# A change to a kernel

A Trainium2 kernel in raw Bass. Each change is traced through the code before it is run; then its result is given, and at the end why.

## The inputs

The reference program's inputs, by name, type and shape:

~~~text
x: float32 [16, 112, 256]
ctx_1024: float32 [16, 375, 256]
g_xattn: float32 [2]
g_ffn: float32 [2]
L0_xattn_ln_gamma: float32 [256]
L0_xattn_ln_beta: float32 [256]
L0_xattn_w_q: float32 [256, 1024]
L0_xattn_w_kv: float32 [256, 2048]
L0_xattn_w_out: float32 [1024, 256]
L0_xattn_b_out: float32 [256]
L0_xattn_gate: float32 [1]
L0_ffn_w_freq_real: float32 [256, 256]
L0_ffn_w_freq_imag: float32 [256, 256]
L0_ffn_bias: float32 [256]
L1_xattn_Wq: float32 [256, 256]
L1_xattn_bq: float32 [256]
L1_xattn_Wk: float32 [256, 256]
L1_xattn_bk: float32 [256]
L1_xattn_Wv: float32 [256, 256]
L1_xattn_bv: float32 [256]
L1_ffn_scale: float32 [256]
L1_ffn_gate_w: float32 [16, 256]
L1_ffn_gate_b: float32 [16]
L1_ffn_mlp1_w: float32 [16, 512, 256]
L1_ffn_mlp1_b: float32 [16, 512]
L1_ffn_mlp2_w: float32 [16, 256, 256]
L1_ffn_mlp2_b: float32 [16, 256]
~~~

## The kernel

This version passes the check below. Parts that the changes do not touch are left out, as marked.

~~~python
from contextlib import ExitStack
import numpy as np
import concourse.bass as bass
from concourse import mybir
F32 = mybir.dt.float32
F32R = mybir.dt.float32r
I32 = mybir.dt.int32
ALU = mybir.AluOpType
ACT = mybir.ActivationFunctionType
AX = mybir.AxisListType
B, TQ, D = 16, 112, 256
SK = 375
KT = D // 128
NH, DH = 16, 64
NP = NH // 2
INNER = NH * DH
KEYT, NKEY = 125, 3
SKE = SK + 1
NE, TOPK = 16, 4
HID = 256
# ... lines 21 to 25 left out
PLACE, WEIGHT = range(2)
PLACES = B * TQ * TOPK
PLANNED = (B - 3, B - 1)
SURE = [((b + 1) * TQ * TOPK - NE * (TILE - 1) + TILE - 1) // TILE for b in PLANNED]
N_A = SURE[0]
N_B = PLACES // TILE - N_A
N_P = NE
AB_WIDTH = 40
TILES = N_A + N_B + N_P
TILE_A, TILE_B, TILE_P = 0, N_A, N_A + N_B
B_FIRST = 4
ORDER = (list(range(N_A + B_FIRST)) + [TILE_P + n for n in range(N_P)] + [TILE_B + n for n in range(B_FIRST, N_B)])
# ... lines 38 to 44 stand in the diff
S_AT = {at: n for n, at in ON_S.items()}
TILE_SLOTS = [at for at in range(22, 48) for _ in range(1 + int(at % 3 == 0))]
TILE_SLOTS += [48, 49, 50] + [at for at in range(51, 56) for _ in range(2)]
SLOT_TILES = {at: [k for k, a in enumerate(TILE_SLOTS) if a == at] for at in TILE_SLOTS}
EPS = 1e-5
ALPHA, LIMIT = 1.702, 7.0
class Event:
    def __init__(self, handle, per, unit=1):
        self.handle, self.per, self.unit = handle, per, unit
    def wait_ge(self, eng, step, k, shift=0):
        n = step.off + shift
        fixed = (self.per * n + k) * self.unit
        if step.reg is None:
            if fixed > 0:
                eng.wait_ge(self.handle, fixed)
        else:
            eng.wait_ge(self.handle, step.reg * (self.per * self.unit) + fixed)
    def done(self, ins):
        ins.then_inc(self.handle, self.unit)
class Step:
    def __init__(self, reg, off, par, heads=True, tail=True, load=True):
        self.reg, self.off, self.par = reg, off, par
        self.heads, self.tail, self.load = heads, tail, load
# ... lines 68 to 75 left out
        self.eng, self.semaphore, self.n = eng, semaphore, 0
# ... lines 77 to 79 left out
    def wait_ge(self):
        self.eng.wait_ge(self.semaphore, self.n)
# ... lines 82 to 84 left out
    def wait_ge(self, eng, n):
        if n > 0:
            eng.wait_ge(self.handle, n)
# ... lines 88 to 90 left out
BATCH = [Step(None, b, b % 2) for b in range(B)]
def due(slot, at):
    b, rest = divmod(slot - at, PERIOD)
    return BATCH[b] if rest == 0 and 0 <= b < B else None
def build(nc, x, ctx, g_xattn, g_ffn, ln_gamma, ln_beta, w_q, w_kv, w_out, b_out, gate, w_re, w_im,
# ... lines 96 to 98 left out
    with top:
        def sb(name, shape, dt=F32, scope=top):
            return scope.enter_context(nc.sbuf_tensor(name, shape, dt))
        def sem(name):
            return top.enter_context(nc.semaphore(name))
        def event(name, per, unit=1):
            return Event(sem(name), per, unit)
        ident = sb("ident", [128, 128])
        earlier = sb("earlier", [128, NE, NE])
        ones = sb("ones", [128, 128])
        seen = sb("seen", [TQ, NE])
        b1_r = sb("b1_r", [128, HID], F32R)
        sel = sb("sel", [128, TILES], F32R)
        tile_f = sb("tile_f", [128, 1])
        with ExitStack() as place:
            wkv = [sb(f"wkv{n}", [128, KT, 2 * INNER], F32R, place) for n in range(2)]
        with ExitStack() as place:
            tile_bufs = {name: sb(name, [128, n, w], dt, place) for name, n, w, dt in (
                ("tT_hi", 2, 2 * D, F32R), ("tT_lo", 2, 2 * D, F32R), ("u", 2, D, F32), ("sg", 2, D, F32),
                ("s_f", 2, D, F32), ("ysb", YB, D, F32), ("xg", XB, D, F32),
                ("listed", TILE, 2, F32), ("owner_i", 1, 4 * AB_WIDTH + N_P, I32))}
        arena = sb("arena", [128, 8 * 1024])
        with ExitStack() as place:
# ... lines 122 to 128 stand in the diff
        places = nc.dram_tensor("places", (PLACES + LISTS * TILE, D), F32).ap()
        b1_row = nc.dram_tensor("b1_row", (2 * NE, HID), F32).ap()
        base = nc.dram_tensor("base", (B * TQ, D), F32).ap()
        ld_expert = [sem(f"ld_expert{n}") for n in range(NE)]
        ld_b1 = sem("ld_b1")
        f_sent, f_sent_rows = sem("f_sent"), sem("f_sent_rows")
        def load_expert(eng, n):
            (room, slot), e = ROOMS[n], TURN[n]
            at = room[:, slot * 1024:(slot + 1) * 1024]
            eng.dma_start(at[:, 0:512].rearrange("p (k h) -> p k h", k=HT),
                          mlp1_w[e:e + 1, :, :].rearrange("e (k p two) h -> two p (e k) h", two=2, p=128)[0]
                          ).then_inc(ld_expert[n], 16)
            eng.dma_start(at[:, 512:1024].rearrange("p (k i) -> p k i", k=KT),
                          mlp2_w[e:e + 1, :, :].rearrange("e (k p) i -> p (e k) i", p=128)
                          ).then_inc(ld_expert[n], 16)
        def pair(name):
            return top.enter_context(nc.psum_tensor(name, [128, 2, 512], F32))
        banks = (pair("ps_kv"), pair("ps_s"), pair("ps_pt"), pair("ps_ot"))
        ROOMS = [(stage_w, n) for n in range(4)] + [(arena, n) for n in range(8)] + [(arena, n) for n in range(4)]
        WB = [banks[1][:, n, :] for n in range(2)]
        c_wt, c_whi, c_wlo = Count(sem("c_wt")), Count(sem("c_whi")), Count(sem("c_wlo"))
        def turn_half(eng, n, half, bank):
            room, slot = ROOMS[n]
            at = room[:, slot * 1024 + half * 512:slot * 1024 + (half + 1) * 512]
# ... lines 153 to 168 left out
        def weights_turned(eng, n):
            for half in range(2):
                c_wlo.wait_ge(eng, 2 * S_USE[n] + half - 1)
                c_wt.done(turn_half(eng, n, half, WB[half]))
        def weights_high(eng, n):
            for half in range(2):
                c_wt.wait_ge(eng, 2 * S_USE[n] + half + 1)
                c_whi.done(eng.activation(split_place(n, half, 0), WB[half][:, :], ACT.Copy))
        def weights_low(eng, n):
            for half in range(2):
# ... lines 179 to 190 stand in the diff
            bk1, Wv1, bv1, rms_scale, gate_w, gate_b, mlp2_b, dft, mlp1_b, out):
    scope = ExitStack()
    with scope:
        def t(name, shape, dt=F32):
            return sb(name, shape, dt, scope)
# ... lines 196 to 199 left out
        xnT = t("xnT", [128, KT, TQ])
        ctxT_hi, ctxT_lo, ctx_in = [None] * 2, [None] * 2, [None] * 3
        ctxT_hi[0] = t("ctxT_hi0", [128, KT, SKE], F32R)
# ... lines 203 to 212 stand in the diff
        pT_hi = t("pT_hi", [KEYT, 2, NKEY, TQ], F32R)
        pT_lo = t("pT_lo", [KEYT, 2, NKEY, TQ], F32R)
        wo = t("wo", [128, NP, D])
        with ExitStack() as place:
            base_sb = sb("base_sb", [128, B, D], F32, place)
# ... lines 218 to 222 left out
        wv1 = t("wv1", [128, KT, D])
# ... lines 224 to 246 left out
        b2 = t("b2", [NE, D])
        cols = t("cols", [128, 5, KT])
# ... lines 249 to 253 left out
        before = t("before", [TQ, TQ])
# ... lines 255 to 272 left out
        at = t("at", [TQ, TOPK], I32)
# ... lines 274 to 283 left out
        onehot = t("onehot", [TQ, 2, NE])
        first_i, first_p_i = t("first_i", [TQ, 1], I32), t("first_p_i", [TQ, 1], I32)
        done_i = t("done_i", [TQ, YB], I32)
# ... lines 287 to 293 stand in the diff
        OT = ps_ot[:, 0, :]
        TL = ps_ot[:, 1, :]
        w1, w2 = ([w_e[:, :, n + i, :, :] for i in range(2)] for n in (0, 2))
        xg, tT_hi, tT_lo, u, sg, s_f, ysb, listed = (
            tile_bufs[name] for name in ("xg", "tT_hi", "tT_lo", "u", "sg", "s_f", "ysb", "listed"))
        owner_i = tile_bufs["owner_i"][0:1, 0, :]
        T, H, Y = S, PT, OT
        ld_wkv = [sem(f"ld_wkv{n}") for n in range(4)]
        ld_wq = [sem(f"ld_wq{n}") for n in range(2)]
# ... lines 303 to 308 stand in the diff
        s_wkv = sem("s_wkv")
        s_wkv_lo = [sem(f"s_wkv_lo{n}") for n in range(4)]
        s_su_pe = sem("s_su_pe")
        s_su = sem("s_su")
        s_sel = sem("s_sel")
        s_fill, f_filled, f_spare, f_zero = sem("s_fill"), sem("f_filled"), sem("f_spare"), sem("f_zero")
        s_plan, f_list, f_list_p = sem("s_plan"), [sem(f"f_list{n}") for n in range(2)], sem("f_list_p")
        f_bias, f_base, f_base_in = sem("f_bias"), sem("f_base"), sem("f_base_in")
        f_x = [sem(f"f_x{n}") for n in range(XB)]
        f_z = [sem(f"f_z{n}") for n in range(YB)]
        f_zb = [sem(f"f_zb{n}") for n in range(B)]
        f_out, c_sum = sem("f_out"), Count(sem("c_sum"))
        c_turn, c_hi, c_lo = Count(sem("c_turn")), Count(sem("c_hi")), Count(sem("c_lo"))
        c_h, c_u, c_sg, c_s = (Count(sem(name)) for name in ("c_h", "c_u", "c_sg", "c_s"))
        c_y, c_yb = Count(sem("c_y")), Count(sem("c_yb"))
        c_add = [Count(sem(f"c_add{n}")) for n in range(2)]
        s_ch = sem("s_ch")
        s_ct = sem("s_ct")
        e_x = event("e_x", 1, 16)
        e_ctx = event("e_ctx", 1, 16)
        kv_pe, kv_act, kv_dve = sem("kv_pe"), sem("kv_act"), sem("kv_dve")
# ... lines 330 to 335 stand in the diff
        e_rinv = event("e_rinv", NP)
        e_prob = event("e_prob", NP)
        e_pt_pe = event("e_pt_pe", NP)
        e_pt_hi = event("e_pt_hi", NP)
        e_pt_lo = event("e_pt_lo", NP)
        e_o = event("e_o", NP)
        e_oT = event("e_oT", NP)
        e_xb0 = event("e_xb0", 1)
        e_tl = event("e_tl", 11)
# ... lines 345 to 356 left out
        e_mask = event("e_mask", 1)
        e_seen = event("e_seen", 1)
        e_sent = event("e_sent", 1)
        e_at = event("e_at", 1)
        scale_h = float(DH) ** -0.5
# ... lines 362 to 378 stand in the diff
                    ("n", 0, PLANNED[1], 39), ("o", 0, PLANNED[1], 46), ("p", 0, PLANNED[1], 48),
                    ("l", 0, PLANNED[1], 50)]
        AT_LN, AT_XN, AT_XB0 = -10, -9, 6
        T_EARLY = {20: 0, 28: 6, 29: 7, 30: 8, 32: 9, 33: 10}
        T_LATE = {21: 1, 22: 2, 24: 3, 25: 4, 26: 5}
# ... lines 384 to 390 stand in the diff
        def kv_groups(slot):
            own = [(due(slot, at), kind, n) for kind, n, at in KV_AT]
            own += [(BATCH[b], kind, n) for kind, n, b, at in KV_ONCE if PERIOD * b + at == slot]
            return [use for use in own if use[0]]
        AT_PLAN = {PLANNED[0]: tuple(range(41, 51)), PLANNED[1]: (40, 41, 41, 42, 42, 43, 43, 44, 44, 45)}
        AT_LIST_P, AT_LIST = 46, {PLANNED[0]: 52, PLANNED[1]: 47}
        KV_ORDER = [(kind, n, step.off) for slot in range(FIRST, LAST) for step, kind, n in kv_groups(slot)]
        KV_USE = {use: i for i, use in enumerate(KV_ORDER)}
        KV_HI, KV_LO, ONLY_DVE = [0], [0], "enpol"
# ... lines 400 to 418 stand in the diff
        LISTED = [KV_LO[KV_USE["l", 0, b] + 1] for b in PLANNED]
        LISTED_P = KV_LO[KV_USE["p", 0, PLANNED[1]] + 1]
        OWNED = [KV_LO[KV_USE["o", 0, b] + 1] for b in PLANNED]
        BY_PE = (1, 4, 6, 9, 12)
        ADDS = ([b for b in range(B) if b not in BY_PE], BY_PE)
        def wait_turned(eng, n):
            if n in ON_S:
                c_wt.wait_ge(eng, 2 * S_USE[n] + 2)
            else:
                eng.wait_ge(kv_pe, use_of(BATCH[B - 1], "w", 2 * n + 1) + 1)
# ... lines 429 to 446 left out
        def _(eng):
            def load(dst, src, s):
                eng.dma_start(dst, src).then_inc(s, 16)
            def wide(a):
                return a.rearrange("(k p) n -> p k n", p=128)
            def load_x(b):
                eng.dma_start(x_in[:, b % 2, :], x[b:b + 1, :, :].rearrange("b t d -> t (b d)")
                              ).then_inc(e_x.handle, 16)
            def load_ctx(b):
                eng.dma_start(ctx_in[b % 3][0:KEYT, :, :],
                              ctx[b:b + 1, :, :].rearrange("b (k t) d -> t (b k) d", t=KEYT)
                              ).then_inc(e_ctx.handle, 16)
            def store_base(b):
                eng.wait_ge(kv_dve, KV_LO[use_of(BATCH[b], "e", 0) + 1])
                eng.dma_start(base[b * TQ:(b + 1) * TQ, :], base_row[:, :]).then_inc(f_base, 16)
# ... lines 462 to 470 left out
            load(row_rms[:, :], rms_scale.partition_broadcast(128), ld_vec)
            load(gbrow[:, :], gate_b.partition_broadcast(128), ld_vec)
            for n, c in ((BQ, bq1), (BK, bk1), (RMS, rms_scale)):
                eng.dma_start(cols[:, n, :], c.rearrange("(k p) -> p k", p=128),
                              allow_slow_non_contiguous=True).then_inc(ld_vec, 16)
# ... lines 476 to 522 stand in the diff
            for n in range(12, NE):
                wait_turned(eng, n - 8)
                load_expert(eng, n)
            for n in (10, 11):
                wait_turned(eng, n)
            for k in range(TILES):
# ... lines 529 to 532 left out
                if k in (0, N_A):
                    eng.wait_ge(kv_dve, OWNED[plan_of(k)])
# ... lines 535 to 538 left out
            eng.wait_ge(f_base, 16 * B)
# ... lines 540 to 559 left out
        def _(eng):
# ... lines 561 to 614 left out
            def tail_end(g):
# ... lines 616 to 619 left out
                if tb:
                    e_n3.wait_ge(eng, tb, 1)
                    if tb.off:
                        eng.wait_ge(kv_dve, KV_LO[KV_USE["e", 0, tb.off - 1] + 1])
# ... lines 624 to 628 left out
                if tb:
                    if tb.off:
                        eng.wait_ge(f_sent, 16 * TOPK * tb.off)
                        eng.wait_ge(f_sent_rows, 16 * TOPK * tb.off)
# ... lines 633 to 638 left out
                if tb:
                    eng.wait_ge(kv_dve, KV_LO[use_of(tb, "r", 0) + 1])
                    e_seen.done(eng.tensor_tensor(seen[:, :], seen[:, :], mask[:, :], ALU.add))
                for c in range(TOPK):
                    tb = due(g, AT_SEND[c])
                    if tb:
                        e_at.wait_ge(eng, tb, 1)
                        e_sent.wait_ge(eng, tb, 1)
                        if tb.off == 0 and c == 0:
                            eng.wait_ge(f_filled, 16)
                            eng.wait_ge(f_zero, 16 * NE)
                        eng.indirect_dma_start(
                            entries.rearrange("n (t k) -> (n t) k", k=2),
                            bass.IndirectOffsetOnAxis(at[:, c:c + 1], 0), entry[:, c, :], None
                            ).then_inc(f_sent, 16)
# ... lines 654 to 665 stand in the diff
                if 0 <= j < TILES:
                    n = ORDER[j]
                    eng.wait_ge(kv_dve, listed_by(j))
# ... lines 669 to 671 left out
            def lists(g):
                if g == PERIOD * PLANNED[1] + AT_LIST_P:
                    eng.wait_ge(s_plan, 2)
                    eng.wait_ge(kv_pe, use_of(BATCH[PLANNED[0]], "l", 0) + 1)
                    eng.wait_ge(f_sent, 16 * TOPK * B)
# ... lines 677 to 679 left out
                for which, tb in enumerate(BATCH[b] for b in PLANNED):
                    if g != PERIOD * tb.off + AT_LIST[tb.off]:
                        continue
                    wide = (N_A, N_B)[which]
                    eng.wait_ge(s_plan, (1, 3)[which])
                    if which:
                        eng.wait_ge(kv_pe, use_of(tb, "p", 0) + 1)
                    else:
                        wait_turned(eng, 11)
                    eng.wait_ge(f_sent, 16 * TOPK * (tb.off + 1))
# ... lines 690 to 692 left out
            for g in range(FIRST, LAST):
                if g == AT_BIAS:
                    eng.wait_ge(ld_b1, 32)
                    eng.dma_start(b1_r[0:2 * NE, :], b1_row[:, :]).then_inc(f_bias, 16)
                nx = due(g, AT_LN)
# ... lines 698 to 703 left out
                for p in range(NP):
                    st = due(g, AT_S[p] + 1)
# ... lines 706 to 724 left out
                nx = due(g, AT_XB0)
# ... lines 726 to 731 left out
                for n, turn in ((1, 3), (3, 4)):
                    if g == AT_SPLIT[n]:
                        eng.wait_ge(s_wkv, turn)
                        eng.tensor_tensor(w_kv_part(wkv_lo, n), w_kv_part(w_kv_in, n),
                                          w_kv_part(wkv_hi, n).bitcast(F32), ALU.subtract
                                          ).then_inc(s_wkv_lo[n], 1)
# ... lines 738 to 741 left out
        def _(eng):
# ... lines 743 to 746 left out
            def split(n):
                eng.wait_ge(ld_wkv[n], 16)
                eng.activation(w_kv_part(wkv_hi, n), w_kv_part(w_kv_in, n), ACT.Copy).then_inc(s_wkv, 1)
            def projection(step, kind, n):
# ... lines 751 to 754 left out
                eng.wait_ge(kv_pe, use + 1)
                if kind == "x":
                    for k in range(KT):
                        ins = eng.activation(xnT[:, k, :], bank[:, k * TQ:(k + 1) * TQ], ACT.Identity,
                                             bias=cols[:, BETA, k:k + 1], scale=cols[:, GAMMA, k:k + 1])
# ... lines 760 to 776 stand in the diff
                ins.then_inc(kv_act, 1)
            def exponents(st, p):
                e_max.wait_ge(eng, st, p + 1)
                e_pt_pe.wait_ge(eng, st, p - 1)
                for half in range(2):
# ... lines 782 to 784 left out
            def normed(tb, n):
                e_tl.wait_ge(eng, tb, n + 1)
                e_tl_act.done(eng.activation(nT[:, :, :].rearrange("p k t -> p (k t)"),
                                             TL[:, 0:KT * TQ], ACT.Copy, scale=-0.5))
            def tail(g):
# ... lines 790 to 795 left out
                if tb:
                    e_tl.wait_ge(eng, tb, 7)
# ... lines 798 to 800 left out
                if tb:
                    e_tl.wait_ge(eng, tb, 8)
# ... lines 803 to 816 left out
            def tail_end(g):
# ... lines 818 to 824 left out
                if tb:
                    e_tl.wait_ge(eng, tb, 5)
# ... lines 827 to 830 left out
            def tile(k):
                x, s, own = turns(k)
# ... lines 833 to 840 left out
                if 0 <= j < TILES:
                    n = ORDER[j]
                    eng.wait_ge(kv_dve, listed_by(j))
                    c_y.wait_ge(eng, j + 1)
                    if j >= YB:
                        eng.wait_ge(f_z[j % YB], 16 * (j // YB))
# ... lines 847 to 853 stand in the diff
                    eng.wait_ge(ld_vec, 16 * N_VEC)
                    eng.activation(gt[:, 0:5], gates[:, :], ACT.Tanh).then_inc(s_gates, 1)
                if g == 6:
                    eng.wait_ge(s_rows, 1)
                if g == 20:
                    eng.wait_ge(ld_b1, 32)
                if g in AT_SPLIT:
# ... lines 861 to 867 stand in the diff
                for p in range(NP):
                    st = due(g, AT_O[p] + 1)
                    if st:
                        e_o.wait_ge(eng, st, p + 1)
                        for half in range(2):
                            rows_ = slice(64 * half, 64 * half + 64)
# ... lines 874 to 877 left out
                for p in range(NP):
                    st = due(g, AT_S[p])
                    if st:
                        exponents(st, p)
                    st = due(g, AT_PT[p])
                    if st:
                        e_pt_pe.wait_ge(eng, st, p + 1)
                        e_o.wait_ge(eng, st, p)
# ... lines 886 to 899 left out
            for n, b in enumerate(ADDS[1]):
                c_sum.wait_ge(eng, n + 1)
                c_add[1].done(eng.activation(base_sb[0:TQ, b, :], KV[n % 2][0:TQ, 0:D], ACT.Copy))
# ... lines 903 to 908 stand in the diff
                if n in (0, 1):
                    ins = eng.tensor_copy(stage[:, at:at + KT, :].rearrange("p k n -> p (k n)"), TL[:, :])
                if n == 2:
                    eng.tensor_copy(nT[:, :, :], cols[:, BQ, :].unsqueeze(2).broadcast_to([128, KT, TQ]))
                    ins = eng.tensor_scalar(wqk[:, :, :].rearrange("p k n -> p (k n)"), TL[:, :],
                                            scale_1, None, ALU.mult)
                if n == 3:
                    eng.tensor_scalar(qbk[:, :], TL[:, 0:KT], scale_1, None, ALU.mult)
                    eng.tensor_copy(kbq[:, :], TL[:, KT:2 * KT])
                    for m in range(HT):
                        half = slice(m * 128, (m + 1) * 128)
# ... lines 920 to 924 left out
                    ins = eng.tensor_copy(gwT[:, :, :].rearrange("p k n -> p (k n)"),
                                          TL[:, AT_GW:AT_GW + KT * NE])
                if n in (4, 5):
                    ins = eng.tensor_scalar(stage[:, at:at + KT, :].rearrange("p k n -> p (k n)"),
                                            TL[:, :], 1.0 / D, None, ALU.mult)
                if n == 6:
                    ins = eng.tensor_copy(fmix[:, :, :].rearrange("p k n -> p (k n)"), TL[:, :])
                ins.then_inc(s_su, 1)
            def projection(step, kind, n):
# ... lines 934 to 937 left out
                eng.wait_ge(kv_pe, use + 1)
                if kind not in ONLY_DVE:
                    eng.wait_ge(kv_act, KV_HI[use + 1])
                if kind == "r":
                    ins = eng.tensor_tensor(pos[:, :], bank[0:TQ, 256:256 + NE], region[:, :], ALU.add)
                if kind == "n":
                    ins = eng.tensor_copy(n_e[:, :], bank[0:TQ, 0:NE])
                if kind == "o":
                    which = PLANNED.index(step.off)
                    own = slice((TILE_A, TILE_B)[which], (TILE_B, TILE_P)[which])
# ... lines 948 to 950 left out
                    ins = eng.tensor_copy(owner_i[:, 2 * which * AB_WIDTH:2 * (which + 1) * AB_WIDTH],
                                          bank[0:1, 0:2 * AB_WIDTH])
                if kind == "l":
                    which = PLANNED.index(step.off)
                    own = slice((TILE_A, TILE_B)[which], (TILE_B, TILE_P)[which])
                    wide = (N_A, N_B)[which]
                    eng.tensor_copy(place_i[:, own], bank[:, 0:wide])
                    ins = eng.tensor_copy(weight[:, own], bank[:, wide:2 * wide])
                if kind == "p":
                    eng.tensor_copy(place_i[:, TILE_P:TILES], bank[:, PLACE * N_P:(PLACE + 1) * N_P])
                    ins = eng.tensor_copy(weight[:, TILE_P:TILES], bank[:, WEIGHT * N_P:(WEIGHT + 1) * N_P])
                if kind == "e":
                    e_xb.wait_ge(eng, step, 3)
                    if step.off:
                        eng.wait_ge(f_base, 16 * step.off)
                    ins = eng.tensor_tensor(base_row[:, :], bank[0:TQ, 0:D], xm[:, :], ALU.add)
                if kind == "w":
                    ins = eng.tensor_tensor(split_place(n // 2, n % 2, 1), bank[:, :],
                                            split_place(n // 2, n % 2, 0).bitcast(F32), ALU.subtract)
                if kind == "c":
# ... lines 971 to 984 stand in the diff
                                            v_hi[0:KEYT, n % NKEY, at].bitcast(F32), ALU.subtract)
                ins.then_inc(kv_dve, 1)
            def stats(chain, src, at):
                chain(eng.bn_stats(at[:, 0:6], src))
# ... lines 989 to 996 left out
            def ahead(g):
                nx = due(g, AT_LN)
                if nx:
                    e_x.wait_ge(eng, nx, 1)
# ... lines 1001 to 1003 left out
                nx = due(g, AT_XN)
                if nx:
                    e_rs_h.wait_ge(eng, nx, 1)
# ... lines 1007 to 1233 left out
            for g in range(FIRST, LAST):
# ... lines 1235 to 1255 left out
                for p in range(NP):
# ... lines 1257 to 1261 left out
                    st = due(g, AT_S[p] + 1)
# ... lines 1263 to 1266 left out
                for p in range(NP):
                    st = due(g, AT_PT[p])
# ... lines 1269 to 1302 left out
        def _(eng):
# ... lines 1304 to 1355 left out
            def projection(step, kind, n):
                use = use_of(step, kind, n)
                bank = KV[use % 2]
                if kind == "x" and n == 0:
                    e_xn.wait_ge(eng, step, 1)
# ... lines 1361 to 1364 left out
                if kind == "e":
                    eng.wait_ge(kv_act, KV_HI[use_of(step, "r", 0) + 1])
                if kind == "q" and n == 0:
                    eng.wait_ge(kv_act, KV_HI[use_of(step, "x", 0) + 1])
                if kind == "q" and step is ZERO:
                    eng.wait_ge(ld_wq[n], 16)
                if kind == "k" and n == 0:
# ... lines 1372 to 1377 stand in the diff
                    eng.wait_ge(s_wkv_lo[2 + n // NKEY], 1)
                if use >= 2:
                    if KV_ORDER[use - 2][0] not in ONLY_DVE:
                        eng.wait_ge(kv_act, KV_HI[use - 1])
                    if KV_ORDER[use - 2][0] not in "xr" or kind == "w":
                        eng.wait_ge(kv_dve, KV_LO[use - 1])
# ... lines 1384 to 1399 left out
                if kind == "o":
                    eng.wait_ge(s_plan, (1, 3)[PLANNED.index(step.off)])
                    wide = (N_A, N_B)[PLANNED.index(step.off)]
# ... lines 1403 to 1410 left out
                if kind == "l":
                    which = PLANNED.index(step.off)
                    wide = (N_A, N_B)[which]
# ... lines 1414 to 1438 left out
                if kind == "v":
                    j, half = n % NKEY, n // NKEY
# ... lines 1441 to 1519 left out
            def tile(k):
                x, s, own = turns(k)
# ... lines 1522 to 1569 left out
            for g in range(FIRST, LAST):
                if g == AT_T0A:
                    eng.wait_ge(s_su, len(SETUP))
                    eng.wait_ge(ld_w, 16 * N_W)
# ... lines 1574 to 1587 stand in the diff
                        e_prob.wait_ge(eng, st, p + 1)
                        e_pt_lo.wait_ge(eng, st, p)
                        for half in range(2):
                            for k in range(NKEY):
                                last = eng.transpose(PT[0:KEYT, half, k * TQ:(k + 1) * TQ],
# ... lines 1593 to 1613 left out
                for p in range(NP):
                    st = due(g, AT_O[p])
# ... lines 1616 to 1660 left out
        args.append(nc.dram_tensor(name, a.shape, mybir.dt.from_np(a.dtype), kind="ExternalInput").ap())
# ... lines 1662 to 1670 left out
~~~

## The check

Each version is built for the chip and then run in the instruction-level simulator with its race detector on. The run must end, and the outputs must be finite and agree with the reference within bounds. A version can fail by a data race, a semaphore race, a deadlock, NaN or inf, wrong values, a read of memory that it has not written, or a refusal by the build. The simulator fills memory that was never written with NaN and refuses most reads of bytes that still belong to an earlier tile.

## Change 1, to the kernel above

~~~diff
--- before.py
+++ after.py
@@ -38,7 +38,7 @@
 XB, YB = 6, 10
 GROUP = 12
 DEPTH = 6
-TURN = (0, 1, 4, 5, 6, 2, 3, 7, 8, 9, 10, 11, 12, 13, 14, 15)
+TURN = (4, 5, 2, 6, 0, 1, 3, 7, 8, 9, 10, 11, 12, 13, 14, 15)
 ON_KV = {0: 11, 1: 12, 2: 13, 3: 14, 4: 15, 5: 16, 7: 17, 9: 18, 11: 19, 13: 20, 15: 21}
 ON_S = {6: 16, 8: 17, 10: 18, 12: 19, 14: 20}
 S_USE = {n: i for i, n in enumerate(ON_S)}
@@ -122,7 +122,10 @@
             w_e = sb("w_e", [128, NE, 4, KT, HID], F32R, place)
         with ExitStack() as place:
             zb = sb("zb", [128, B, TOPK * D], F32, place)
-        acc = sb("acc", [128, B, D])
+        q_nat = sb("q_nat", [128, 2, NP // 2, TQ], F32R)
+        k_low = sb("k_low", [128, 2, SKE], F32R)
+        qx_lo = sb("qx_lo", [128, 2, NP, TQ], F32R)
+        zeros = sb("zeros", [128, 656])[:, 0:D]
         stage_w = sb("stage_w", [128, 4 * 1024])
         entries = nc.dram_tensor("entries", (LISTS, TILE * 2), F32).ap()
         rows_by_expert = nc.dram_tensor("rows_by_expert", ((NONE + 1) * TILE, D), F32).ap()
@@ -179,12 +182,12 @@
                 c_whi.wait_ge(eng, 2 * S_USE[n] + half + 1)
                 c_wlo.done(eng.tensor_tensor(split_place(n, half, 1), WB[half][:, :],
                                              split_place(n, half, 0).bitcast(F32), ALU.subtract))
-        program(nc, sb, event, sem, banks, ident, acc, earlier, ones, seen, sel, tile_f, wkv, stage_w, tile_bufs,
+        program(nc, sb, event, sem, banks, ident, q_nat, k_low, qx_lo, zeros, earlier, ones, seen, sel, tile_f, wkv, stage_w, tile_bufs,
                 b1_r, w_e, zb, c_wt, c_wlo, turn_half, split_place, weights_turned, weights_high, weights_low, load_expert, base, entries,
                 rows_by_expert, places, b1_row, ld_b1, f_sent, f_sent_rows, x, ctx, g_xattn,
                 g_ffn, ln_gamma, ln_beta, w_q, w_kv, w_out, b_out, gate, w_re, w_im, ffn_bias, Wq1, bq1, Wk1,
                 bk1, Wv1, bv1, rms_scale, gate_w, gate_b, mlp2_b, dft, mlp1_b, out)
-def program(nc, sb, event, sem, banks, ident, acc, earlier, ones, seen, sel, tile_f, wkv, stage_w, tile_bufs,
+def program(nc, sb, event, sem, banks, ident, q_nat, k_low, qx_lo, zeros, earlier, ones, seen, sel, tile_f, wkv, stage_w, tile_bufs,
             b1_r, w_e, zb, c_wt, c_wlo, turn_half, split_place, weights_turned, weights_high, weights_low, load_expert, base, entries,
             rows_by_expert, places, b1_row, ld_b1, f_sent, f_sent_rows, x, ctx, g_xattn,
             g_ffn, ln_gamma, ln_beta, w_q, w_kv, w_out, b_out, gate, w_re, w_im, ffn_bias, Wq1, bq1, Wk1,
@@ -203,10 +206,8 @@
         ctxT_lo[0] = t("ctxT_lo0", [128, KT, SKE], F32R)
         for n in (1, 2):
             ctx_in[n] = t(f"ctx_in{n}", [128, NKEY, D])
-        k_hi = t("k_hi", [128, NP, SKE], F32R)
-        k_lo = t("k_lo", [128, NP, SKE], F32R)
-        q_hi = t("q_hi", [128, NP, TQ], F32R)
-        q_lo = t("q_lo", [128, NP, TQ], F32R)
+        kx = t("kx", [128, NP, 2, SKE], F32R)
+        qx_hi = t("qx_hi", [128, 2, NP, TQ], F32R)
         v_hi = t("v_hi", [128, NKEY, INNER], F32R)
         v_lo = t("v_lo", [128, NKEY, INNER], F32R)
         prob = t("prob", [128, 2, 2, SK])
@@ -287,7 +288,6 @@
         place_i, plan_p = t("place_i", [128, TILES], I32), t("plan_p", [TQ, 1])
         weight = t("weight", [128, TILES])
         filler = stage_w[:, 0:4 * TILE].rearrange("p (n k) -> p n k", k=2)
-        zeros = stage_w[:, 3 * 1024:3 * 1024 + D]
         filler_i = stage_w[:, 6 * TILE:8 * TILE].bitcast(I32)
         ps_kv, S, PT, ps_ot = banks
         KV = [ps_kv[:, n, :] for n in range(2)]
@@ -303,6 +303,7 @@
         ld_ln, ld_w, ld_stage, ld_vec = sem("ld_wq"), sem("ld_w"), sem("ld_stage"), sem("ld_vec")
         s_ident = sem("s_ident")
         s_zero = sem("s_zero")
+        s_low = sem("s_low")
         s_gates = sem("s_gates")
         s_rows = sem("s_rows")
         s_gamma = sem("s_gamma")
@@ -330,6 +331,7 @@
         e_mv_h = event("e_mv_h", 1)
         e_rs_h = event("e_rs_h", 1)
         e_xn = event("e_xn", 1)
+        f_q, f_k = sem("f_q"), [sem(f"f_k{n}") for n in range(2)]
         e_s = event("e_s", NP)
         e_max = event("e_max", NP)
         e_exp = event("e_exp", NH)
@@ -362,17 +364,16 @@
         scale_1 = float(D) ** -0.5
         PASSES = ((0, 0), (0, 1), (1, 0))
         ctxT = (ctxT_hi, ctxT_lo)
-        kk = (k_hi, k_lo)
-        qq = (q_hi, q_lo)
+        qx = (qx_hi, qx_lo)
         qk = (qk_hi, qk_lo)
         vv = (v_hi, v_lo)
         pT = (pT_hi, pT_lo)
         AT_S = [2 * p for p in range(NP)]
         AT_PT = [2 * p + 3 for p in range(NP)]
         AT_O = [2 * p + 4 for p in range(NP)]
-        KV_AT = (("k", 2, 0), ("v", 2, 1), ("k", 3, 3), ("q", 1, 4), ("k", 4, 5), ("v", 3, 6),
-                 ("k", 5, 7), ("v", 4, 8), ("k", 6, 9), ("v", 5, 10), ("k", 7, 11), ("x", 0, -6),
-                 ("c", 0, -4), ("c", 1, -3), ("q", 0, -2), ("k", 0, -2), ("k", 1, -1), ("v", 0, -1),
+        KV_AT = (("k", 2, 1), ("v", 2, 2), ("k", 3, 3), ("q", 1, 4), ("k", 4, 5), ("v", 3, 6),
+                 ("k", 5, 7), ("v", 4, 8), ("k", 6, 9), ("v", 5, 10), ("k", 7, 11), ("x", 0, -7),
+                 ("c", 0, -5), ("c", 1, -4), ("q", 0, -4), ("k", 0, -3), ("k", 1, -2), ("v", 0, -1),
                  ("v", 1, 0), ("r", 0, 36), ("e", 0, 38))
         KV_ONCE = [("w", 2 * n + half, B - 1, at) for n, at in ON_KV.items() for half in range(2)]
         KV_ONCE += [("n", 0, PLANNED[0], 39), ("o", 0, PLANNED[0], 51), ("l", 0, PLANNED[0], 56),
@@ -384,7 +385,7 @@
         AT_T0A = 19
         FIRST, LAST = AT_LN, PERIOD * (B - 1) + 56
         LAST_BODY = PERIOD * (B - 1)
-        AT_FILL, AT_BIAS = 5, 24
+        AT_ZEROS, AT_FILL, AT_BIAS = 5, 20, 24
         AT_ZERO = tuple(range(8, 8 + 2 * NE, 2))
         AT_SEND = (41, 42, 43, 44)
         ZERO = BATCH[0]
@@ -400,19 +401,24 @@
         for kind, n, b in KV_ORDER:
             KV_HI.append(KV_HI[-1] + int(kind not in ONLY_DVE))
             KV_LO.append(KV_LO[-1] + int(kind != "x"))
+        Q_MOVES, K_MOVES = 6 * 16, 2 * 16
+        def queries(b, half):
+            return Q_MOVES * (2 * b + half)
+        def keys(b, p):
+            return K_MOVES * ((NP * b + p) // 2)
         def use_of(step, kind, n):
             return KV_USE[kind, n, step.off]
         TL_READ = {0: (0, 1), 1: (1, 1), 2: (1, 2), 3: (2, 2), 4: (3, 3), 5: (4, 4), 6: (5, 4),
                    7: (6, 4), 8: (6, 5), 9: (7, 5), 10: (7, 6)}
-        w_kv_in = acc[:, :, :].rearrange("p b d -> p (b d)").rearrange("p (k n) -> p k n", k=KT)
-        stage = acc
+        w_kv_in = stage_w[:, :].rearrange("p (k n) -> p k n", k=KT)
+        stage = stage_w[:, :].rearrange("p (b d) -> p b d", d=D)
         b1_in = (n3[0:NE, :], xm[0:NE, :])
         b1_hi, b1_lo = (a.bitcast(F32R) for a in (cmp_b[0:NE, :, :].rearrange("p a b -> p (a b)"), row[0:NE, :]))
         gw_in = cmp_a[0:NE, :, :].rearrange("p a b -> p (a b)")
         ST_WK, ST_RE, ST_IM, ST_COS, ST_SIN, ST_NSIN, ST_A, ST_B = range(0, 8 * KT, KT)
         SETUP = (9, 10, 11, 12, 14, 15, 17)
         AT_GATES = 2
-        AT_SPLIT = (-2, 1, -1, 3)
+        AT_SPLIT = (-3, 1, -1, 3)
         AT_GW = 3 * KT
         FULL = [k for k in range(TILES) if ORDER[k] < TILE_P]
         FULL_AT = {k: n for n, k in enumerate(FULL)}
@@ -476,47 +482,74 @@
             load(gw_in, gate_w, ld_stage)
             for m in range(HT):
                 load(b1_in[m], mlp1_b[:, m * 256:(m + 1) * 256], ld_stage)
-            e_xn.wait_ge(eng, BATCH[0], 1)
-            load_x(1)
-            for n in range(4):
-                eng.wait_ge(s_wkv_lo[n], 1)
-            load(stage[:, ST_WK:ST_WK + KT, :], wide(Wk1), ld_stage)
-            load(stage[:, ST_A:ST_A + KT, :], wide(Wq1), ld_stage)
-            load(stage[:, ST_RE:ST_RE + KT, :], wide(w_re), ld_stage)
-            load(stage[:, ST_IM:ST_IM + KT, :], wide(w_im), ld_stage)
-            for n, at in enumerate((ST_COS, ST_SIN, ST_NSIN)):
-                load(stage[:, at:at + KT, :], wide(dft[n]), ld_stage)
-            load(wo[:, :, :], wide(w_out), ld_w)
-            load(wv1[:, :, :], wide(Wv1), ld_w)
-            load(b2[:, :], mlp2_b, ld_w)
-            eng.wait_ge(kv_pe, use_of(ZERO, "c", 0) + 1)
-            load_ctx(1)
-            eng.wait_ge(s_su, 4)
-            for n, part in enumerate((b1_hi, b1_lo)):
-                eng.dma_start(b1_row[n * NE:(n + 1) * NE, :], part.bitcast(F32)).then_inc(ld_b1, 16)
-            for b in range(2, B):
-                e_xn.wait_ge(eng, BATCH[b - 1], 1)
-                e_xb0.wait_ge(eng, BATCH[b - 2], 1)
-                load_x(b)
-                eng.wait_ge(kv_pe, use_of(BATCH[b - 1], "c", 0) + 1)
-                if b >= 3:
-                    e_tl.wait_ge(eng, BATCH[b - 3], 8)
-                load_ctx(b)
-                if b >= 3:
-                    store_base(b - 3)
-                if b == 2:
-                    eng.wait_ge(s_fill, 2)
+            def move(step, kind, n):
+                eng.wait_ge(kv_dve, KV_LO[use_of(step, kind, n) + 1])
+                if kind == "q":
+                    pairs = slice(n * NP // 2, (n + 1) * NP // 2)
+                    for head in range(2):
+                        own = slice(64 * head, 64 * head + 64)
+                        for half in range(2):
+                            eng.dma_start(qx_hi[64 * half:64 * half + 64, head, pairs, :].bitcast(F32),
+                                          q_nat[own, 0, :, :].bitcast(F32)).then_inc(f_q, 16)
+                        eng.dma_start(qx_lo[0:64, head, pairs, :].bitcast(F32),
+                                      q_nat[own, 1, :, :].bitcast(F32)).then_inc(f_q, 16)
+                if kind == "k":
+                    for head in range(2):
+                        eng.dma_start(kx[64:128, n, head, :].bitcast(F32),
+                                      k_low[64 * head:64 * head + 64, n % 2, :].bitcast(F32)
+                                      ).then_inc(f_k[n % 2], 16)
+            for g in range(FIRST, LAST_BODY + 13):
+                for step, kind, n in kv_groups(g - 1):
+                    if kind in "qk":
+                        move(step, kind, n)
+                if g == -8:
+                    e_xn.wait_ge(eng, BATCH[0], 1)
+                    load_x(1)
+                if g == 4:
+                    for n in range(4):
+                        eng.wait_ge(s_wkv_lo[n], 1)
+                    load(stage[:, ST_WK:ST_WK + KT, :], wide(Wk1), ld_stage)
+                    load(stage[:, ST_A:ST_A + KT, :], wide(Wq1), ld_stage)
+                    load(stage[:, ST_RE:ST_RE + KT, :], wide(w_re), ld_stage)
+                    load(stage[:, ST_IM:ST_IM + KT, :], wide(w_im), ld_stage)
+                    for n, at in enumerate((ST_COS, ST_SIN, ST_NSIN)):
+                        load(stage[:, at:at + KT, :], wide(dft[n]), ld_stage)
+                    load(wo[:, :, :], wide(w_out), ld_w)
+                    load(wv1[:, :, :], wide(Wv1), ld_w)
+                    load(b2[:, :], mlp2_b, ld_w)
+                if g == 5:
+                    eng.wait_ge(kv_pe, use_of(ZERO, "c", 0) + 1)
+                    load_ctx(1)
+                if g == 14:
+                    eng.wait_ge(s_su, 4)
+                    for n, part in enumerate((b1_hi, b1_lo)):
+                        eng.dma_start(b1_row[n * NE:(n + 1) * NE, :], part.bitcast(F32)).then_inc(ld_b1, 16)
+                if g == AT_FILL + 2:
+                    eng.wait_ge(s_fill, 3)
                     eng.dma_start(entries.rearrange("(p n) w -> p (n w)", p=128),
                                   filler.rearrange("p n k -> p (n k)")).then_inc(f_filled, 16)
-                    eng.wait_ge(f_filled, 16)
                     eng.dma_start(rows_by_expert[NONE * TILE:(NONE + 1) * TILE, :], zeros
                                   ).then_inc(f_spare, 16)
-                if b == 6:
-                    eng.wait_ge(f_spare, 16)
-                    eng.wait_ge(f_zero, 16 * NE)
-                if 6 <= b < 10:
-                    load_expert(eng, b - 6)
-            store_base(B - 3)
+                nx = due(g, -23)
+                if nx and nx.off >= 2:
+                    e_xn.wait_ge(eng, BATCH[nx.off - 1], 1)
+                    e_xb0.wait_ge(eng, BATCH[nx.off - 2], 1)
+                    load_x(nx.off)
+                nx = due(g, -16)
+                if nx and nx.off >= 2:
+                    eng.wait_ge(kv_pe, use_of(BATCH[nx.off - 1], "c", 0) + 1)
+                    if nx.off >= 3:
+                        e_tl.wait_ge(eng, BATCH[nx.off - 3], 8)
+                    load_ctx(nx.off)
+                    if nx.off == 6:
+                        eng.wait_ge(f_filled, 16)
+                        eng.wait_ge(f_spare, 16)
+                        eng.wait_ge(f_zero, 16 * NE)
+                    if 6 <= nx.off < 10:
+                        load_expert(eng, nx.off - 6)
+                tb = due(g, 40)
+                if tb:
+                    store_base(tb.off)
             eng.wait_ge(kv_pe, max(use_of(BATCH[B - 1], "k", NP - 1), use_of(BATCH[B - 1], "v", 5)) + 1)
             for n in range(4, 12):
                 load_expert(eng, n)
@@ -654,12 +687,14 @@
                         eng.indirect_dma_start(
                             rows_by_expert[:, :], bass.IndirectOffsetOnAxis(at[:, c:c + 1], 0), row[:, :], None
                             ).then_inc(f_sent_rows, 16)
+                if g == AT_ZEROS:
+                    eng.memset(zeros, 0.0).then_inc(s_fill, 1)
                 if g == AT_FILL:
+                    eng.wait_ge(s_su, len(SETUP))
                     eng.memset(filler[:, :, :], 0.0)
-                    eng.memset(zeros, 0.0)
                     eng.iota(filler_i[:, :], pattern=[[1, 2 * TILE]], base=PLACES, channel_multiplier=2 * TILE
                              ).then_inc(s_fill, 1)
-                    eng.wait_ge(s_fill, 1)
+                    eng.wait_ge(s_fill, 2)
                     eng.tensor_copy(filler[:, :, PLACE], filler_i[:, :]).then_inc(s_fill, 1)
             def tile(k):
                 j = k - 6
@@ -760,17 +795,19 @@
                 if kind == "r":
                     ins = eng.activation(rT[:, :], bank[0:NE, 0:TQ], ACT.Copy)
                 if kind == "w":
-                    if n == 2 * 3:
+                    if n == 2 * 1:
                         e_xb0.wait_ge(eng, BATCH[B - 1], 1)
                     ins = eng.activation(split_place(n // 2, n % 2, 0), bank[:, :], ACT.Copy)
                 if kind == "c":
                     ins = eng.activation(ctxT_hi[step.par][:, n, 0:SK], bank[:, 0:SK], ACT.Copy)
                 if kind == "q":
-                    pairs = slice(n * NP // 2, (n + 1) * NP // 2)
-                    ins = eng.activation(q_hi[:, pairs, :].rearrange("p a t -> p (a t)"),
+                    if queries(step.off, n):
+                        eng.wait_ge(f_q, queries(step.off, n))
+                    ins = eng.activation(q_nat[:, 0, :, :].rearrange("p a t -> p (a t)"),
                                          bank[:, 0:NP // 2 * TQ], ACT.Copy, scale=scale_h)
                 if kind == "k":
-                    ins = eng.activation(k_hi[:, n, :], bank[:, 0:SKE], ACT.Copy)
+                    eng.activation(kx[:, n, 0, :], bank[:, 0:SKE], ACT.Copy)
+                    ins = eng.activation(kx[0:64, n, 1, :], bank[64:128, 0:SKE], ACT.Copy)
                 if kind == "v":
                     ins = eng.activation(v_hi[0:KEYT, n % NKEY, n // NKEY * 512:(n // NKEY + 1) * 512],
                                          bank[0:KEYT, :], ACT.Copy)
@@ -847,7 +884,7 @@
                     c_yb.done(eng.activation(ysb[:, j % YB, :], Y[:, 0:D], ACT.Copy,
                                              scale=weight[:, n:n + 1]))
             for g in range(FIRST, LAST):
-                if g == -6:
+                if g == -7:
                     eng.wait_ge(ld_ln, 32)
                     eng.wait_ge(s_gamma, 1)
                 if g == AT_GATES:
@@ -861,7 +898,7 @@
                     split(AT_SPLIT.index(g))
                 if g in AT_ZERO:
                     if g == AT_ZERO[0]:
-                        eng.wait_ge(s_fill, 2)
+                        eng.wait_ge(s_fill, 1)
                     e = AT_ZERO.index(g)
                     eng.dma_start(rows_by_expert[e * REGION:(e + 1) * REGION, :].rearrange("(p n) d -> p n d", p=128),
                                   zeros.unsqueeze(1).broadcast_to([128, REGION // 128, D])).then_inc(f_zero, 16)
@@ -903,6 +940,7 @@
         @block.vector
         def _(eng):
             ch, ct = Chain(eng, s_ch), Chain(eng, s_ct)
+            eng.memset(qx_lo[64:128, :, :, :].bitcast(F32), 0.0).then_inc(s_low, 1)
             def setup(n):
                 eng.wait_ge(s_su_pe, n + 1)
                 at = {0: ST_WK, 1: ST_A, 4: ST_A, 5: ST_B}.get(n)
@@ -971,14 +1009,15 @@
                     ins = eng.tensor_tensor(ctxT_lo[step.par][:, n, 0:SK], bank[:, 0:SK],
                                             ctxT_hi[step.par][:, n, 0:SK].bitcast(F32), ALU.subtract)
                 if kind == "q":
-                    pairs = slice(n * NP // 2, (n + 1) * NP // 2)
                     ins = eng.scalar_tensor_tensor(
-                        q_lo[:, pairs, :].rearrange("p a t -> p (a t)"), bank[:, 0:NP // 2 * TQ], scale_h,
-                        q_hi[:, pairs, :].bitcast(F32).rearrange("p a t -> p (a t)"), ALU.mult,
+                        q_nat[:, 1, :, :].rearrange("p a t -> p (a t)"), bank[:, 0:NP // 2 * TQ], scale_h,
+                        q_nat[:, 0, :, :].bitcast(F32).rearrange("p a t -> p (a t)"), ALU.mult,
                         ALU.subtract)
                 if kind == "k":
-                    ins = eng.tensor_tensor(k_lo[:, n, :], bank[:, 0:SKE],
-                                            k_hi[:, n, :].bitcast(F32), ALU.subtract)
+                    if keys(step.off, n):
+                        eng.wait_ge(f_k[n % 2], keys(step.off, n))
+                    ins = eng.tensor_tensor(k_low[:, n % 2, :], bank[:, 0:SKE],
+                                            kx[:, n, 0, :].bitcast(F32), ALU.subtract)
                 if kind == "v":
                     at = slice(n // NKEY * 512, (n // NKEY + 1) * 512)
                     ins = eng.tensor_tensor(v_lo[0:KEYT, n % NKEY, at], bank[0:KEYT, :],
@@ -1372,6 +1411,7 @@
                     eng.wait_ge(kv_dve, KV_LO[use_of(step, "c", 1) + 1])
                     if step is ZERO:
                         eng.wait_ge(s_zero, 3)
+                        eng.wait_ge(s_low, 1)
                 if kind == "k" and n % 4 == 0 and step is ZERO:
                     eng.wait_ge(s_wkv_lo[n // 4], 1)
                 if kind == "v" and n % NKEY == 0 and step is ZERO:
@@ -1574,14 +1614,13 @@
                 for p in range(NP):
                     st = due(g, AT_S[p])
                     if st:
-                        eng.wait_ge(kv_dve, KV_LO[max(use_of(st, "q", p // 4), use_of(st, "k", p)) + 1])
+                        eng.wait_ge(f_q, queries(st.off, p // 4) + Q_MOVES)
+                        eng.wait_ge(f_k[p % 2], keys(st.off, p) + K_MOVES)
                         e_exp.wait_ge(eng, st, 2 * p)
-                        for n, (i, j) in enumerate(PASSES):
-                            for half in range(2):
-                                rows_ = slice(64 * half, 64 * half + 64)
-                                last = eng.matmul(S[0:TQ, half, 0:SKE], qq[i][rows_, p, :],
-                                                  kk[j][rows_, p, :], start=(n == 0),
-                                                  stop=(n == len(PASSES) - 1))
+                        for half in range(2):
+                            for n in range(2):
+                                last = eng.matmul(S[0:TQ, half, 0:SKE], qx[n][:, half, p, :], kx[:, p, half, :],
+                                                  start=(n == 0), stop=(n == 1))
                         e_s.done(last)
                     st = due(g, AT_PT[p])
                     if st:
~~~

### Trace

1. The hunks in order.
- `TURN` reorders experts: n=0..6 now give 4, 5, 2, 6, 0, 1, 3.
- `acc` goes; `q_nat`, `k_low`, `qx_lo` and `zeros` take its place ahead of `stage_w`.
- The `program` arguments follow.
- `k_hi/k_lo/q_hi/q_lo` become `kx`, `qx_hi`.
- New semaphores: `s_low`, `f_q`, two `f_k`.
- `KV_AT` slots move, and so do `AT_FILL` (20) and `AT_SPLIT`; `AT_ZEROS` (5) is new. Counters `queries` and `keys` appear.
- `w_kv_in` and `stage` move onto `stage_w`.
- The sync stream becomes a slot loop with `move`.
- Pool's zero fill is split off and `s_fill` now reaches 3.
- ACT "q", "k" and "w" bodies and DVE "q" and "k" bodies change, with a DVE memset of `qx_lo[64:128]`.
- PE waits on `s_low`, and the score matmuls use K=128 in two passes.

2. Space and overlays. `acc` held 16*256*4 = 16384 bytes. The new set is 3584 + 3008 + 7168 + 2624 = 16384. Inside `program`, 12032*2 + 3584*2 = 31232 is replaced by `kx` 24064 + `qx_hi` 7168 = 31232. Each piece is a multiple of 32 bytes, so every later address stays. `zeros` is a slice of a 656-wide tensor, all of it within the 16384.

3. Score arithmetic. For head 0, `kx[0:64,n,0]` is k high, and `kx[64:128,n,0]` gets `k_low[0:64]` by DMA. For head 1, `kx[0:64,n,1]` is `bank[64:128]`, and the upper rows get `k_low[64:128]`. `qx_hi` holds q high twice; `qx_lo` holds q low over zeros. Two passes give hi·hi + hi·lo + lo·hi, the old three products. DMA source and target are both [64,4,112] for q and [64,376] for k. The two halves write separate banks of `S`, with `start=(n == 0)` in each. The values agree.

4. Is the upper half of `kx[:, n, 0, :]` overwritten while DVE still subtracts it? `move` waits `kv_dve` for that use, and DVE waited `kv_act`, incremented by the second activation. The first activation precedes it on ACT's FIFO. PE reuses the bank only after both counts. Ordered.

5. `f_q`: two heads times three DMAs is 6*16 = 96. Batch 0 half 0: ACT waits nothing and PE waits 96. Half 1: ACT waits 96 before touching `q_nat`, PE waits 192. Batch 7 half 0: ACT waits 1344, PE 1440. Batch 15 half 1: ACT 2976, PE 3072. Since the next q moves start only after the earlier 96 arrived, DMAs still in flight cannot fill the count for one another. The Trainium skill's DMA page warns of exactly that sharing, and the ACT wait removes it.

6. `f_k`: 32 per use. p=0 and p=1 wait from 0; p=2 requires 32 before DVE rewrites `k_low[:,0]`; p=7 of batch 0 requires 96, and batch 15 p=7 requires 32*63 = 2016. PE adds 32 each time. The k order 0,1,2..7 over slots -3,-2,1,3,5,7,9,11 is ascending, so parity buffers alternate as counted. DVE's wait again keeps one move per parity in flight.

7. Can `qx_hi` or `kx` be overwritten before PE has read it? The definition of `PERIOD` is left out; the stores (b=0..13 from slot +40 within `LAST_BODY + 13`) and the score slots 0..14 fit 16. With 16, q0 of the next batch is at slot 12 and pairs 0..3 are read at 0..6; k0 is at 13 after S0. PE starts and finishes matmuls in program order, so `kv_pe` carries the reads to ACT, then to DVE, then to the DMA. This holds.

8. Zero rows: the DVE memset on `qx_lo[64:128]` increments `s_low`, and PE waits for it at k0 of `ZERO`, ahead of slot 0. DMA writes only rows 0:64 of that tensor. No uninitialised row enters the product.

9. Does the sync loop deadlock? At g, it first moves slot g-1. g=-8 waits xn of slot -9. k0 moves at -2, k1 at -1, k2 at 2, k3 at 4 before that slot's loads, q1 at 5, k4 at 6. g=4 waits splits, the last issued on Pool in slot 3. g=14 waits `s_su` 4, DVE slot 12. g=22 waits `s_fill` 3, Pool slot 20, itself behind setup slot 17. Middle trip b=8: load_x at 105 needs xn of slot 103 and xb0 of slot 102; load_ctx at 112 needs c0 of slot 107 and tail slot 109. Base store b waits "e" at slot +38 from slot +40, while "e" of b+1 comes at +54. The last move, k7 of batch 15, is at +12, inside `range(FIRST, LAST_BODY + 13)`. Waits all point backward.

10. Counts lost with removed code: base stores were 0..12 then 13; the new loop gives 0..13. Loads of x 2..15 and ctx 2..15 all occur, as do experts 0..3 at b=6..9.

11. `stage_w` now holds raw weights, then stage, then filler, then rooms. Stage loads wait all four `s_wkv_lo`. Pool's filler waits `s_su` 7, which follows PE's last setup. `load_expert` at b=6 waits `f_filled`, `f_spare` and `f_zero`. `s_fill`: zeros 1, iota 2, copy 3, with Pool waiting 2 and ACT waiting 1. ACT's first use is slot 8, after Pool slot 5. Each threshold has one way to be met.

12. Split order: ACT turns are n=0 (-3), 2 (-1), 1 (1), 3 (3); Pool waits 3 for n=1 and 4 for n=3. k0 at -3 and v0 at -1 meet splits in their own slots, as in the old table; c1 precedes q0 at -4. x moves to -7, after xn at -9, and ACT's `ld_ln` wait moves with it.

13. Expert overlays. `w_e` gives 8192 bytes per expert from the base of `q_nat`. Experts 0,1 cover the new buffers and are written for n=4,5 in slots 15,16, after S7 in slot 14, through `kv_pe`. Expert 2 covers rooms 0,1, written at slot 13 after turns 11,12. Expert 3 covers rooms 2,3, written in slot 16 after 13,14. Expert 5 was n=3 with the `e_xb0` guard at `2 * 3`; it is now n=1 and the guard is `2 * 1`. Expert 6 at slot 14 cannot reach `kx` pair 7: even the printed tensors before `kx` put that pair past its range. Expert 4 lies on a tensor declared in left-out lines, now written from slot 11, after q1 (4), v5 (10) and k7; what those lines hold is not visible.

14. Legality. Reading `bank[64:128]` into partitions 0:64 keeps 64 lanes and starts on quadrants. F32-to-F32 bitcast DMAs from sync do not cast, so HWDGE is allowed. Float32r matmul operands now come from DMA copies of values already written as F32R, and from a bitcast zero memset. Would the build demand an F32R writer? The Trainium skill does not say; the bytes themselves are already rounded. The open risk stays there. Four added semaphores on roughly 150 stay below the 256 on the core, of which some are reserved.

15. Weighing. No printed line yields a race, a cycle or a wrong value. The riskiest access is the DMA into `kx[64:128, n, head, :]` over data DVE reads, closed by `eng.wait_ge(kv_dve, KV_LO[use_of(step, kind, n) + 1])` and on PE by the `f_k` wait. What remains is expert 4's earlier write and the float32r producer rule. The forecast is a pass.

Verdict before the run: it passes the check (chance of passing: 79 in 100).

### Result

The version passed the check. It also gave the right result on a Trainium2 chip.

## Why change 1 passed

A near version failed with a data race:

~~~text
RaceCondition: Single-core race (core 0)
READ(cols) without proper synchronization with prior op WRITE(cols) that updates ld_wq to 32, but this READ only waited on ld_wq >= 0. The prior op is SDMA packets on SWDGE queue 0 (qPoolDynamic) engines 0,1,2,3,4,5,6,7,8,9,10,11,12,13,14,15 (#1 on engine 0).
Prior Instruction I-2105 :  PL DMACopy out=[dt.float32@cols_set+2:[[10, 128], [1, 2], [1, 1]]] in=[dt.float32@in_L0_xattn_ln_beta_set:[[1, 128], [128, 2], [1, 1]]] queue=qPoolDynamic mode=Copy oob_is_err=True cce_op=AluOpType.bypass single_packet=False ant_dge_precooked=False  update:S[ld_wq]+=16
[cut]
~~~

From that version to this one:

~~~diff
--- before.py
+++ after.py
@@ -885,5 +885,5 @@
                                              scale=weight[:, n:n + 1]))
             for g in range(FIRST, LAST):
-                if g == -6:
+                if g == -7:
                     eng.wait_ge(ld_ln, 32)
                     eng.wait_ge(s_gamma, 1)
~~~

The easiest break is batch 0's `("x", 0, -7)`. Its ACT projection reads `bias=cols[:, BETA, k:k + 1]` and `scale=cols[:, GAMMA, k:k + 1]`, which loads and a gamma step fill. ACT orders itself behind them once, through `eng.wait_ge(ld_ln, 32)` and `eng.wait_ge(s_gamma, 1)`. This change moves "x" from -6 to -7, and `if g == -7:` moves both waits into the same slot. They stand at the head of ACT's loop body, and the x projection's own `kv_pe` wait does not cover `cols`.

The near version kept `if g == -6:`, so ACT reached the x activation one slot before its waits. Its message fits: the write of `cols` from `ln_beta` updates `ld_wq` (the name given to `ld_ln`) to 32, and a read of `cols` "only waited on ld_wq >= 0". The reading instruction is cut; likely it is this activation. The rule comes from the code and the message: on its own engine, a one-time wait guards only what is issued after it.

Elsewhere, the moves into `qx_hi`, `qx_lo` and `kx` are held by `kv_dve` before each DMA and by `f_q` and `f_k` before the score matmuls.

The trace in hindsight. The forecast was right. Step 12 touches the deciding place, "ACT's `ld_ln` wait moves with it", but does not name `cols` or say what an unmoved wait would allow; step 15 ranks the `kx` DMA as riskiest instead. The 16384 and 31232 bytes, 1344, 1440, 2976, 3072 and 2016, and slots 105, 112, 107 and 109 all hold. Step 7 and the slot counts of step 9 rest on `PERIOD`, whose line is left out. Step 9 samples waits before saying that all point backward. Step 13 leaves expert 4 partly unseen, and step 14's "roughly 150" is a guess. The pass settles that the build accepts the F32R operands filled by DMA and memset, and that the simulator finds no race from expert 4's write; the chip run adds only a right result.

To carry over. When a change moves an engine's first use of a loaded constant to an earlier slot, check that the one-time slot-keyed wait guarding that constant moves at least as early on the same engine and stands before the use.
